# A change to a kernel

A Trainium2 kernel in raw Bass. Each change is traced through the code before it is run; then its result is given, and at the end why.

## The inputs

From the reference program:

~~~python
kernel_name = 'mk_dlrm_tower_d1_rec_r8_4a1598'
~~~

The reference program's inputs, by name, type and shape:

~~~text
r_dense_t: float32 [512, 256]
ids: int32 [512, 26]
tbl_0: float32 [1250, 64]
tbl_1: float32 [125000, 64]
tbl_2: float32 [125000, 64]
tbl_3: float32 [125000, 64]
tbl_4: float32 [1250, 64]
tbl_5: float32 [12500, 64]
tbl_6: float32 [1250, 64]
tbl_7: float32 [1000, 64]
tbl_8: float32 [12500, 64]
tbl_9: float32 [12500, 64]
tbl_10: float32 [1000, 64]
tbl_11: float32 [1000, 64]
tbl_12: float32 [1000, 64]
tbl_13: float32 [12500, 64]
tbl_14: float32 [1000, 64]
tbl_15: float32 [12500, 64]
tbl_16: float32 [12500, 64]
tbl_17: float32 [1250, 64]
tbl_18: float32 [1250, 64]
tbl_19: float32 [1250, 64]
tbl_20: float32 [1000, 64]
tbl_21: float32 [12500, 64]
tbl_22: float32 [1000, 64]
tbl_23: float32 [1250, 64]
tbl_24: float32 [1000, 64]
tbl_25: float32 [1000, 64]
W_top1: float32 [768, 512]
b_top1: float32 [512]
W_top2: float32 [512, 256]
b_top2: float32 [256]
W_top3: float32 [256, 1]
L0_rec_Wd: float32 [128, 256]
L0_rec_gd: float32 [128]
L0_rec_bd: float32 [128]
L0_rec_Ws: float32 [128, 64]
L0_rec_gs: float32 [128]
L0_rec_bs: float32 [128]
L0_rec_Wsi: float32 [32, 26]
L0_rec_gsi: float32 [32]
L0_rec_bsi: float32 [32]
L0_rec_Wl: float32 [512, 528]
L0_rec_gl: float32 [512]
L0_rec_bl: float32 [512]
~~~

## The kernel

This version passes the check below.

~~~python
from contextlib import ExitStack
import concourse.bass as bass
from concourse import mybir
F32 = mybir.dt.float32
F32R = mybir.dt.float32r
BF16 = mybir.dt.bfloat16
I32 = mybir.dt.int32
ALU = mybir.AluOpType
ACT = mybir.ActivationFunctionType
AX_X = mybir.AxisListType.X
P = 128
B = 512
N = 26
D = 64
E = 128
PR = 32
DD = 256
MAXD, DIMS = 512, 384
H1, H2 = 512, 256
EPS = 1e-5
BB = P // PR
R = BB * N
GT = 4
GB = BB * GT
KS = 8
TB = GB * KS
TILES = B // TB
G_LAG, S_LAG, Y_LAG, YN_LAG, Z_LAG = 1, 2, 3, 4, 5
OUTPUTS, NORMALISE, LAYER1, LAYER2, LAYER3 = 14, 18, 18, 22, 23
OUTPUT_PARTS = (0, 1, 9, 18, 27)
LAYER1_PARTS = (0, 2, 8, 14, 20)
ACT_SPREAD = ((8, 0, (0, 1)), (9, 0, (2, 3)), (12, 1, (0, 1)), (13, 1, (2,)))
DVE_SPREAD = ((13, 1, (3,)),)
SPLIT = (11, 14)
LAST_ACT_SPREAD = ((8, 0, (0, 1)), (9, 0, (2, 3)), (12, 1, (0, 1)))
LAST_DVE_SPREAD = ((12, 1, (2, 3)),)
LAST_SPLIT = (10, 13)
FILL = ()
BACK = LAYER3 // KS
STEPS = (TILES - 2) * KS + LAYER3 + 1
QC = 8
YW = PR + 2
NSPLIT = 9
COLS = {}
def _cols():
    at = 0
    for name, width in [("wsi", PR), ("gs", 1), ("gd", 1), ("bd", 1), ("gp", 1), ("bp", 1), ("gq", QC + 1),
                        ("bq", QC), ("gl", 3), ("bl", 3), ("b1", 4), ("b2", 2), ("w3", 2), ("bs", E)]:
        COLS[name] = (at, at + width)
        at += width
    return at
NPAR = _cols()
CC = {}
def _ccols():
    at = 0
    for name, width in [("ident", P), ("centre", P), ("ones", P), ("eps", 1), ("block", BB), ("mp", PR),
                        ("mq", QC * PR), ("split", 6)]:
        CC[name] = (at, at + width)
        at += width
    return at
NCON = _ccols()
def dlrm_program(nc, table, ids, par_d, con_d, ws_d, wd_d, dense_d, wl_d, wx_d, w1_d, w2_d, out):
    with ExitStack() as ctx:
        def sb(name, shape, dt=F32):
            return ctx.enter_context(nc.sbuf_tensor(name, shape, dt))
        def sem(name):
            return ctx.enter_context(nc.semaphore(name))
        par = sb("par", [P, NPAR])
        con = sb("con", [P, NCON])
        idx_all = sb("idx_all", [R, B // BB + 1], I32)
        idx = sb("idx", [R, KS, GT], I32)
        pace = sb("pace", [R, 1], I32)
        ws2 = sb("ws2", [P, P])
        wsc = sb("wsc", [P, P])
        wsg = sb("wsg", [P, P])
        wst = sb("wst", [P, P])
        wst_hi = sb("wst_hi", [P, P], F32R)
        wst_lo = sb("wst_lo", [P, P], F32R)
        gram = sb("gram", [P, P])
        wsic = sb("wsic", [P, PR])
        fold = sb("fold", [R, BB, PR])
        wd = sb("wd", [P, 2, E])
        dense = sb("dense", [P, 2, B])
        wl_raw = sb("wl_raw", [P, QC + 1, MAXD])
        wl_part = sb("wl_part", [P, 2, MAXD])
        wl_last = sb("wl_last", [P, MAXD])
        wl_hi = sb("wl_hi", [P, QC + 1, MAXD], F32R)
        wl_lo = sb("wl_lo", [P, QC + 1, MAXD], F32R)
        w1 = sb("w1", [P, 5, H1])
        w2 = sb("w2", [P, 4, H2])
        bs_row = sb("bs_row", [NSPLIT, E], BF16)
        sw_row = sb("sw_row", [NSPLIT, GB, PR], BF16)
        split_in = sb("split_in", [NSPLIT, E + PR])
        split_rest = sb("split_rest", [NSPLIT, 2, E + PR])
        split_part = sb("split_part", [NSPLIT, 3, E + PR], BF16)
        split_sel = sb("split_sel", [NSPLIT, 2, E + PR])
        mean = sb("mean", [P, 8])
        wl_mean = sb("wl_mean", [P, QC + 1])
        wl_bias = sb("wl_bias", [P, QC + 1])
        wl_pass = sb("wl_pass", [P, MAXD])
        fold_mean = sb("fold_mean", [P, 4])
        gg = sb("gg", [P, QC + 1])
        sel = sb("sel", [P, QC, PR + 1])
        sel2 = sb("sel2", [P, QC, PR])
        xt = sb("xt", [P, B])
        xrow = sb("xrow", [P, 4, E])
        xsq = sb("xsq", [P, E])
        xvar = sb("xvar", [P, 4])
        xstd = sb("xstd", [P, 4])
        xrstd = sb("xrstd", [P, 4])
        emb = sb("emb", [R, KS, GT * D])
        embt = sb("embt", [P, 2, 2 * R])
        prod = sb("prod", [R, GT, D])
        evar = sb("evar", [R, 2, GT])
        estd = sb("estd", [R, 2, GT])
        erstd = sb("erstd", [R, 2, GT])
        embs = sb("embs", [R, 2, GT * D])
        smat = sb("smat", [P, 2, GB * PR], F32R)
        ysq = sb("ysq", [P, GB, PR])
        yvar = sb("yvar", [P, 2, GB])
        ystd = sb("ystd", [P, 2, GB])
        yrstd = sb("yrstd", [P, 2, GB])
        yn = sb("yn", [P, 2, GB, YW])
        zs = sb("zs", [P, B // GB, GT, YW])
        feat = sb("feat", [P, QC + 1, B])
        feat_hi = sb("feat_hi", [P, QC + 1, TB], F32R)
        feat_lo = sb("feat_lo", [P, QC + 1, TB], F32R)
        zsq = sb("zsq", [P, MAXD])
        zvar = sb("zvar", [P, 1])
        zstd = sb("zstd", [P, 1])
        zrstd = sb("zrstd", [P, 1])
        zrow = sb("zrow", [P, 3, P])
        zn = sb("zn", [P, 3, TB])
        h1 = sb("h1", [P, 4, TB])
        h2 = sb("h2", [P, 2, TB])
        y_out = sb("y_out", [1, B])
        def pb(name):
            return ctx.enter_context(nc.psum_tensor(name, [P, 512], F32))
        ps_t, ps_g, ps_s, ps_z, ps_a, ps_b = (pb(f"ps_{n}") for n in "tgszab")
        ps_y = [pb(f"ps_y{n}") for n in range(2)]
        tail_zt = (ps_t, ps_g, ps_s)
        tail_l1 = (ps_y[0], ps_y[1], ps_b, ps_z)
        tail_l2 = (ps_t, ps_g)
        def pv(name, rows=P):
            a, b = COLS[name]
            return par[0:rows, a:b]
        def cv(name, rows=P):
            a, b = CC[name]
            return con[0:rows, a:b]
        ids_in, par_in, con_in, ws_in = sem("ids_in"), sem("par_in"), sem("con_in"), sem("ws_in")
        dense_in, wd_in, wx_in, w1_in, w2_in = sem("dense_in"), sem("wd_in"), sem("wx_in"), sem("w1_in"), sem("w2_in")
        wl_in = [sem(f"wl_in{n}") for n in range(4)]
        emb_in = [sem(f"emb_in{k}") for k in range(KS)]
        out_done = sem("out_done")
        idx_done = sem("idx_done")
        cleared = sem("cleared")
        chain = sem("chain")
        ones_set, table_warm = sem("ones_set"), sem("table_warm")
        wsc_mm, gram_mm, wst_mm, sw_mm = sem("wsc_mm"), sem("gram_mm"), sem("wst_mm"), sem("sw_mm")
        fold_done = sem("fold_done")
        wsic_done, wsc_done, wsg_done = sem("wsic_done"), sem("wsc_done"), sem("wsg_done")
        wd_done, group_weights, rows_done = sem("wd_done"), sem("group_weights"), sem("rows_done")
        x_mm, xvar_done, xstd_done, xrow_done = sem("x_mm"), sem("xvar_done"), sem("xstd_done"), sem("xrow_done")
        xt_mm, xt_done, xsum_mm, xsum_done = sem("xt_mm"), sem("xt_done"), sem("xsum_mm"), sem("xsum_done")
        sel_done, fold_mm, wsum_done, wl_bias_done = sem("sel_done"), sem("fold_mm"), sem("wsum_done"), sem("wl_bias_done")
        fold_mean_done, wl_split = sem("fold_mean_done"), sem("wl_split")
        feat_hi_done, feat_lo_done = sem("feat_hi_done"), sem("feat_lo_done")
        wl_scaled, wl_folded = sem("wl_scaled"), sem("wl_folded")
        t_done, embt_done, quad_done, evar_done = sem("t_done"), sem("embt_done"), sem("quad_done"), sem("evar_done")
        estd_done, embs_done, s_done = sem("estd_done"), sem("embs_done"), sem("s_done")
        smat_hi, smat_lo = sem("smat_hi"), sem("smat_lo")
        y_done, ysq_done, yvar_done, ystd_done = sem("y_done"), sem("ysq_done"), sem("yvar_done"), sem("ystd_done")
        prod_done, erstd_done, yrstd_done, zrstd_done = sem("prod_done"), sem("erstd_done"), sem("yrstd_done"), sem("zrstd_done")
        yn_done, z_done, zs_done = sem("yn_done"), sem("z_done"), sem("zs_done")
        feat_act, feat_dve = sem("feat_act"), sem("feat_dve")
        wl_done, zsq_done, zrow_done, zt_mm = sem("wl_done"), sem("zsq_done"), sem("zrow_done"), sem("zt_mm")
        zstd_done, zn_done, l1_done, h1_done = sem("zstd_done"), sem("zn_done"), sem("l1_done"), sem("h1_done")
        h1_dve, h2_dve = sem("h1_dve"), sem("h2_dve")
        l2_done, h2_done, l3_done, y_ready = sem("l2_done"), sem("h2_done"), sem("l3_done"), sem("y_ready")
        block = ctx.enter_context(nc.Block())
        def wait(eng, s, value):
            if not isinstance(value, int) or value > 0:
                eng.wait_ge(s, value)
        def has(s):
            return not isinstance(s, int) or 0 <= s < TILES * KS
        def at(s, n):
            return isinstance(s, int) and s == n
        def tile_work(i, k, works, last_works=()):
            for pieces, first, end in ((works, 0, TILES - 1), (last_works, TILES - 1, TILES)):
                for offset, work in pieces:
                    t = i - offset // KS
                    if offset % KS == k and (first <= t < end if isinstance(t, int) else first == 0):
                        work(t)
        def spread(eng, copy, t, half, blocks, done):
            wait(eng, zs_done, KS * t + 4 * (half + 1))
            src = zs[:, bass.ds(KS * t + 4 * half, 4), :, :].rearrange("p k r c -> p c (k r)")
            dst = feat[:, :, bass.ds(TB * t + TB // 2 * half, TB // 2)].rearrange("p c (m j) -> p c m j", j=BB)
            for u in blocks:
                n = QC + 1 if u < 2 else QC
                for j in range(BB):
                    last = copy(dst[u * PR:(u + 1) * PR, 0:n, :, j], src[j * PR:(j + 1) * PR, u:u + 4 * (n - 1) + 1:4, :])
            last.then_inc(done, 1)
        def run_steps(eng, step):
            for i in range(BACK):
                for k in range(KS):
                    step(i, k)
            with eng.Fori(BACK, TILES) as i:
                for k in range(KS):
                    step(i, k)
            for s in range(TILES * KS, STEPS):
                step(s // KS, s % KS)
        @block.sync
        def _(sp):
            sp.dma_start(idx_all[:, :], ids).then_inc(ids_in, 16)
            sp.dma_start(ws2[:, :], ws_d).then_inc(ws_in, 16)
            sp.dma_start(con[:, :], con_d).then_inc(con_in, 16)
            sp.dma_start(par[:, :], par_d).then_inc(par_in, 16)
            sp.dma_start(wd[:, :, :], wd_d).then_inc(wd_in, 16)
            for n in range(4):
                if n > 1:
                    sp.wait_ge(emb_in[n - 2], 16 * GT)
                if n == 2:
                    sp.dma_start(dense[:, :, :], dense_d).then_inc(dense_in, 16)
                sp.dma_start(wl_raw[:, 2 * n:2 * n + 2, :], wl_d[:, 2 * n:2 * n + 2, :]).then_inc(wl_in[n], 16)
            sp.wait_ge(cleared, 2)
            sp.dma_start(wl_raw[0:PR, QC, :], wx_d).then_inc(wx_in, 16)
            for n in range(2):
                sp.wait_ge(emb_in[2 + n], 16 * GT)
                cs = slice(3 * n, 3 + 2 * n)
                sp.dma_start(w1[:, cs, :], w1_d[:, cs, :]).then_inc(w1_in, 16)
            sp.wait_ge(emb_in[4], 16 * GT)
            sp.dma_start(w2[:, :, :], w2_d).then_inc(w2_in, 16)
            sp.wait_ge(y_ready, TILES)
            sp.dma_start(out, y_out[0:1, :]).then_inc(out_done, 16)
            sp.wait_ge(out_done, 16)
        @block.gpsimd
        def _(pool):
            nc.gpsimd.memset(gram[:, :], 0.0).then_inc(cleared, 1)
            nc.gpsimd.memset(wl_raw[:, QC, :], 0.0).then_inc(cleared, 1)
            nc.gpsimd.memset(feat[:, QC, :], 0.0).then_inc(cleared, 1)
            nc.gpsimd.memset(wl_last[:, :], 0.0).then_inc(cleared, 1)
            pool.wait_ge(ids_in, 16)
            base = idx_all[:, B // BB:B // BB + 1]
            def gather_tile(i):
                for k in range(KS):
                    if k % 4 == 0:
                        wait(pool, embs_done, KS * i - KS + k + 4)
                        nc.gpsimd.tensor_tensor(idx[:, k:k + 4, :].rearrange("p k t -> p (k t)"),
                                                idx_all[:, bass.ds(KS * GT * i + k * GT, 4 * GT)],
                                                base.to_broadcast([R, 4 * GT]), ALU.add).then_inc(idx_done, 1)
                        pool.wait_ge(idx_done, 2 * i + k // 4 + 1)
                        nc.gpsimd.tensor_tensor(pace[:, :], base, base, ALU.add)
                    for t in range(GT):
                        nc.gpsimd.indirect_dma_start(
                            emb[:, k, t * D:(t + 1) * D], None, table,
                            bass.IndirectOffsetOnAxis(ap=idx[:, k, t:t + 1], axis=0)
                        ).then_inc(emb_in[k], 16)
            gather_tile(0)
            with pool.Fori(1, TILES) as i:
                gather_tile(i)
        @block.tensor
        def _(pe):
            mm = nc.tensor.matmul
            pe.wait_ge(con_in, 16)
            pe.wait_ge(ws_in, 16)
            mm(ps_t[:, 0:P], cv("centre"), ws2[:, :], start=True, stop=True).then_inc(wsc_mm, 1)
            pe.wait_ge(wsc_done, 1)
            mm(ps_g[:, 0:P], wsc[:, :], wsc[:, :], start=True, stop=True).then_inc(gram_mm, 1)
            pe.wait_ge(wsg_done, 1)
            nc.tensor.transpose(ps_s[:, 0:P], wsg[:, :], cv("ident")).then_inc(wst_mm, 1)
            pe.wait_ge(wsic_done, 1)
            mm(ps_z[0:NSPLIT, 0:PR], con[0:N, CC["ones"][0]:CC["ones"][0] + NSPLIT], wsic[0:N, :],
               start=True, stop=True).then_inc(sw_mm, 1)
            def x_project():
                pe.wait_ge(wd_done, 1)
                pe.wait_ge(dense_in, 16)
                for m in range(4):
                    for c in range(2):
                        last = mm(ps_a[:, m * E:(m + 1) * E], dense[:, c, m * P:(m + 1) * P], wd[:, c, :],
                                  start=c == 0, stop=c == 1)
                last.then_inc(x_mm, 1)
            def x_transpose():
                pe.wait_ge(xrow_done, 1)
                for m in range(4):
                    last = nc.tensor.transpose(ps_b[:, m * P:(m + 1) * P], xrow[:, m, :], cv("ident"))
                last.then_inc(xt_mm, 1)
            def x_sum():
                pe.wait_ge(xt_done, 1)
                mm(ps_b[0:1, :], con[:, CC["ones"][0]:CC["ones"][0] + 1], xt[:, :], start=True, stop=True).then_inc(xsum_mm, 1)
            def fold_bsi(chunks):
                if chunks[0] == 0:
                    pe.wait_ge(sel_done, 1)
                pe.wait_ge(wl_in[chunks[0] // 2], 16)
                for c in chunks:
                    last = mm(ps_a[0:PR + 1, :], sel[:, c, :], wl_raw[:, c, :], start=c == 0, stop=c == QC - 1)
                if c == QC - 1:
                    last.then_inc(fold_mm, 1)
                    pe.wait_ge(xsum_done, 1)
                    pe.wait_ge(wx_in, 16)
                    mm(ps_b[0:1, :], par[0:PR, COLS["bp"][0]:COLS["bp"][1]], wl_raw[0:PR, QC, :],
                       start=True, stop=True).then_inc(fold_mm, 1)
            first_steps = {1: x_project, 2: x_transpose, 3: lambda: (x_sum(), fold_bsi((0, 1))),
                           **{3 + n: (lambda n=n: fold_bsi((2 * n, 2 * n + 1))) for n in range(1, 4)}}
            products = [(w, feat_hi, c) for c in range(QC + 1) for w in (wl_hi, wl_lo)]
            low_from = len(products)
            products += [(wl_hi, feat_lo, c) for c in range(QC + 1)]
            def outputs(t, part):
                if part == 0:
                    pe.wait_ge(feat_hi_done, 2 * t + 2)
                    pe.wait_ge(wl_folded, 1)
                    wait(pe, zn_done, t)
                for n in range(OUTPUT_PARTS[part], OUTPUT_PARTS[part + 1]):
                    w, f, c = products[n]
                    if n < low_from:
                        pe.wait_ge(wl_split, c + 1)
                    if n == low_from:
                        pe.wait_ge(feat_lo_done, 2 * t + 2)
                    last = mm(ps_a[:, :], f[:, c, :], w[:, c, :], start=n == 0, stop=n == len(products) - 1)
                if part == 3:
                    last.then_inc(wl_done, 1)
            def z_transpose(t):
                pe.wait_ge(zrow_done, t + 1)
                for c in range(3):
                    last = nc.tensor.transpose(ps_a[:, c * TB:(c + 1) * TB], zrow[:, c, :], cv("ident"))
                last.then_inc(zt_mm, 1)
            layer1_products = [(o, c) for o in range(4) for c in (3, 4, 0, 1, 2)]
            def layer1(t, part):
                if part == 0:
                    pe.wait_ge(w1_in, 32)
                    wait(pe, y_ready, t)
                for n in range(LAYER1_PARTS[part], LAYER1_PARTS[part + 1]):
                    o, c = layer1_products[n]
                    if n == 2:
                        pe.wait_ge(zn_done, t + 1)
                    rhs = zn[:, c, :] if c < 3 else dense[:, c - 3, bass.ds(TB * t, TB)]
                    last = mm(ps_b[:, o * TB:(o + 1) * TB], w1[:, c, o * P:(o + 1) * P], rhs, start=c == 3, stop=c == 2)
                if part == 3:
                    last.then_inc(l1_done, 1)
            def layer2(t):
                pe.wait_ge(h1_done, t + 1)
                pe.wait_ge(w2_in, 16)
                for o in range(2):
                    for c in range(4):
                        last = mm(ps_b[:, o * TB:(o + 1) * TB], w2[:, c, o * P:(o + 1) * P], h1[:, c, :],
                                  start=c == 0, stop=c == 3)
                last.then_inc(l2_done, 1)
            def layer3(t):
                pe.wait_ge(h2_done, t + 1)
                for c in range(2):
                    last = mm(ps_b[0:1, 2 * TB:3 * TB], par[:, COLS["w3"][0] + c:COLS["w3"][0] + c + 1], h2[:, c, :],
                              start=c == 0, stop=c == 1)
                last.then_inc(l3_done, 1)
            def step(i, k):
                s = KS * i + k
                if has(s):
                    wait(pe, embt_done, s)
                    for n in range(FILL[s] if isinstance(s, int) and s < len(FILL) else 0):
                        mm(ps_t[:, 2 * P:3 * P], cv("ident"), cv("ident"), start=True, stop=True)
                    pe.wait_ge(emb_in[k], 16 * GT * i + 16 * GT)
                    for h in range(2):
                        last = nc.tensor.transpose(ps_t[:, h * R:(h + 1) * R], emb[:, k, h * P:(h + 1) * P],
                                                   con[0:R, CC["ident"][0]:CC["ident"][0] + R])
                    last.then_inc(t_done, 1)
                g, slot = s - G_LAG, (k - G_LAG) % 2
                if has(g):
                    if at(g, 0):
                        pe.wait_ge(group_weights, 1)
                    pe.wait_ge(embt_done, g + 1)
                    wait(pe, prod_done, g)
                    for h in range(2):
                        last = mm(ps_g[0:R, h * P:(h + 1) * P], embt[:, slot, h * R:(h + 1) * R], gram[:, :],
                                  start=True, stop=True)
                    last.then_inc(quad_done, 1)
                g, slot = s - S_LAG, (k - S_LAG) % 2
                if has(g):
                    if at(g, 0):
                        pe.wait_ge(fold_done, 1)
                    pe.wait_ge(embs_done, g + 1)
                    wait(pe, smat_lo, g)
                    for h in range(2):
                        last = mm(ps_s[:, h * P:(h + 1) * P], embs[:, slot, h * P:(h + 1) * P],
                                  fold[:, :, :], start=True, stop=True)
                    last.then_inc(s_done, 1)
                g, slot = s - Y_LAG, (k - Y_LAG) % 2
                if has(g):
                    if at(g, 0):
                        pe.wait_ge(rows_done, 1)
                    pe.wait_ge(smat_lo, g + 1)
                    wait(pe, yn_done, g - 1)
                    mm(ps_y[slot][:, :], bs_row[:, :], sw_row[:, :, :], start=True, stop=False)
                    mm(ps_y[slot][:, :], wst_hi[:, :], smat[:, slot, :], start=False, stop=False)
                    mm(ps_y[slot][:, :], wst_lo[:, :], smat[:, slot, :], start=False, stop=True).then_inc(y_done, 1)
                g, slot = s - Z_LAG, (k - Z_LAG) % 2
                if has(g):
                    pe.wait_ge(yn_done, g + 1)
                    wait(pe, zs_done, g)
                    for b in range(GB):
                        j, r = b % BB, b // BB
                        last = mm(ps_z[j * PR:(j + 1) * PR, r * YW:(r + 1) * YW], yn[:, slot, b, 0:PR], yn[:, slot, b, :],
                                  start=True, stop=True)
                    last.then_inc(z_done, 1)
                tile_work(i, k, ((LAYER2, layer2),))
                parts = [(OUTPUTS + n, lambda t, n=n: outputs(t, n)) for n in range(4)]
                tile_work(i, k, parts, parts)
                tile_work(i, k, [(NORMALISE, z_transpose)] + [(LAYER1 + n, lambda t, n=n: layer1(t, n)) for n in range(4)]
                          + [(LAYER3, layer3)])
                if isinstance(s, int) and s in first_steps:
                    first_steps[s]()
            run_steps(pe, step)
            def last_tile():
                t = TILES - 1
                def dense_part(o):
                    for c in (3, 4):
                        mm(tail_l1[o][:, 0:TB], w1[:, c, o * P:(o + 1) * P], dense[:, c - 3, TB * t:TB * (t + 1)],
                           start=c == 3, stop=False)
                for part in range(STEPS - OUTPUTS - t * KS, 4):
                    outputs(t, part)
                pe.wait_ge(y_ready, t)
                for o in range(4):
                    dense_part(o)
                for c in range(3):
                    pe.wait_ge(zrow_done, t + c + 1)
                    nc.tensor.transpose(tail_zt[c][:, 0:TB], zrow[:, c, :], cv("ident")).then_inc(zt_mm, 1)
                for c in range(3):
                    pe.wait_ge(zn_done, t + c + 1)
                    for o in range(4):
                        last = mm(tail_l1[o][:, 0:TB], w1[:, c, o * P:(o + 1) * P], zn[:, c, :], start=False, stop=c == 2)
                        if c == 2:
                            last.then_inc(l1_done, 1)
                for c in range(4):
                    if c % 2:
                        pe.wait_ge(h1_dve, (c + 1) // 2)
                    else:
                        pe.wait_ge(h1_done, t + c // 2 + 1)
                    for o in range(2):
                        last = mm(tail_l2[o][:, 0:TB], w2[:, c, o * P:(o + 1) * P], h1[:, c, :], start=c == 0, stop=c == 3)
                        if c == 3:
                            last.then_inc(l2_done, 1)
                pe.wait_ge(h2_done, t + 1)
                pe.wait_ge(h2_dve, 1)
                for c in range(2):
                    last = mm(ps_a[0:1, 0:TB], par[:, COLS["w3"][0] + c:COLS["w3"][0] + c + 1], h2[:, c, :],
                              start=c == 0, stop=c == 1)
                last.then_inc(l3_done, 1)
            last_tile()
        @block.scalar
        def _(act):
            def eps(rows):
                return con[0:rows, CC["eps"][0]:CC["eps"][1]]
            act.wait_ge(ones_set, 1)
            nc.scalar.activation(xstd[:, 0:1], yn[:, 0, 0, PR + 1:PR + 2], ACT.Sqrt).then_inc(table_warm, 1)
            def x_variance():
                act.wait_ge(x_mm, 1)
                for m in range(4):
                    nc.scalar.activation(xsq[:, :], ps_a[:, m * E:(m + 1) * E], ACT.Square,
                                         accum_out=xvar[:, m:m + 1]).then_inc(xvar_done, 1)
                    act.wait_ge(xvar_done, m + 1)
                act.wait_ge(table_warm, 1)
                nc.scalar.activation(xstd[:, :], xvar[:, :], ACT.Sqrt, bias=eps(P), scale=1.0 / E).then_inc(xstd_done, 1)
            def x_affine():
                act.wait_ge(xt_mm, 1)
                nc.scalar.activation(xt[:, :], ps_b[:, :], ACT.Identity, bias=pv("bd"), scale=pv("gd")).then_inc(xt_done, 1)
            def wl_sums(chunks):
                for c in chunks:
                    if c == QC:
                        act.wait_ge(wx_in, 16)
                    else:
                        act.wait_ge(wl_in[c // 2], 16)
                    wait(act, wsum_done, c)
                    nc.scalar.activation(wl_pass[:, :], wl_raw[:, c, :], ACT.Copy, accum_out=wl_mean[:, c:c + 1]).then_inc(wsum_done, 1)
            def folded_weights():
                act.wait_ge(fold_mean_done, 1)
                act.wait_ge(cleared, 4)
                nc.scalar.activation(wl_last[PR:2 * PR, :], ps_a[0:PR, :], ACT.Identity, bias=fold_mean[0:PR, 2:3], scale=pv("gp", PR))
                nc.scalar.activation(wl_last[2 * PR:2 * PR + 1, :], ps_a[PR:PR + 1, :], ACT.Identity, bias=fold_mean[PR:PR + 1, 2:3])
                nc.scalar.activation(wl_last[3 * PR:3 * PR + 1, :], ps_b[0:1, :], ACT.Identity,
                                     bias=fold_mean[0:1, 3:4]).then_inc(wl_folded, 1)
            def wl_scale(chunks):
                act.wait_ge(wl_bias_done, 1)
                act.wait_ge(cleared, 4)
                for c in chunks:
                    rows, part = (P, wl_part[:, c % 2, :]) if c < QC else (PR, wl_last[0:PR, :])
                    wait(act, wl_split, c - 1 if c < QC else 0)
                    for dst in (part, wl_hi[0:rows, c, :]) if c < QC else (part,):
                        nc.scalar.activation(dst, wl_raw[0:rows, c, :], ACT.Identity,
                                             bias=wl_bias[0:rows, c:c + 1], scale=gg[0:rows, c:c + 1]).then_inc(wl_scaled, 1)
                    if c == QC:
                        act.wait_ge(wl_scaled, 2 * QC + 1)
                        act.wait_ge(wl_folded, 1)
                        nc.scalar.activation(wl_hi[:, c, :], wl_last[:, :], ACT.Copy).then_inc(wl_scaled, 1)
            wl_sums((0, 1, 2, 3))
            first_steps = {0: lambda: wl_sums((4, 5)), 1: lambda: (x_variance(), wl_sums((6,))),
                           2: lambda: (x_affine(), wl_sums((7, 8))), 8: folded_weights,
                           **{s: (lambda c=c: wl_scale((c,))) for c, s in enumerate((3, 4, 5, 6, 7, 11, 12, 14, 15))}}
            def copy(dst, src):
                return nc.scalar.activation(dst, src, ACT.Copy)
            def wait_features(t, half):
                last = isinstance(t, int) and t == TILES - 1
                act.wait_ge(feat_act, len(ACT_SPREAD) * t + (len(LAST_ACT_SPREAD) if half and last else 2 * (half + 1)))
                if half:
                    act.wait_ge(feat_dve, len(DVE_SPREAD) * (t + 1))
                wait(act, wl_done, t)
                act.wait_ge(xsum_done, 1)
            def feat_high(t, half):
                rows = bass.ds(TB * t + TB // 2 * half, TB // 2)
                nc.scalar.activation(feat_hi[:, :, half * TB // 2:(half + 1) * TB // 2], feat[:, :, rows], ACT.Copy).then_inc(feat_hi_done, 1)
            def deviation(t):
                act.wait_ge(wl_done, t + 1)
                nc.scalar.activation(zsq[:, :], ps_a[:, :], ACT.Square, accum_out=zvar[:, :]).then_inc(zsq_done, 1)
                act.wait_ge(zsq_done, t + 1)
                nc.scalar.activation(zstd[:, :], zvar[:, :], ACT.Sqrt, bias=eps(P), scale=1.0 / MAXD).then_inc(zstd_done, 1)
            def normalise(t):
                act.wait_ge(zrstd_done, t + 1)
                nc.scalar.activation(zrow[:, :, :], ps_a[:, 0:DIMS], ACT.Copy, scale=zrstd[:, 0:1]).then_inc(zrow_done, 1)
            def affine_z(c, src):
                gl, bl = COLS["gl"][0] + c, COLS["bl"][0] + c
                return nc.scalar.activation(zn[:, c, :], src, ACT.Identity, bias=par[:, bl:bl + 1], scale=par[:, gl:gl + 1])
            def take_transposed(t):
                act.wait_ge(zt_mm, t + 1)
                for c in range(3):
                    last = affine_z(c, ps_a[:, c * TB:(c + 1) * TB])
                last.then_inc(zn_done, 1)
            def relu1(t):
                act.wait_ge(l1_done, t + 1)
                for o in range(4):
                    last = nc.scalar.activation(h1[:, o, :], ps_b[:, o * TB:(o + 1) * TB], ACT.Relu, bias=par[:, COLS["b1"][0] + o:COLS["b1"][0] + o + 1])
                last.then_inc(h1_done, 1)
            def relu2(t):
                act.wait_ge(l2_done, t + 1)
                for o in range(2):
                    last = nc.scalar.activation(h2[:, o, :], ps_b[:, o * TB:(o + 1) * TB], ACT.Relu,
                                                bias=par[:, COLS["b2"][0] + o:COLS["b2"][0] + o + 1])
                last.then_inc(h2_done, 1)
            def result(t):
                act.wait_ge(l3_done, t + 1)
                nc.scalar.activation(y_out[0:1, bass.ds(TB * t, TB)], ps_b[0:1, 2 * TB:3 * TB], ACT.Copy).then_inc(y_ready, 1)
            def step(i, k):
                s = KS * i + k
                if has(s):
                    act.wait_ge(t_done, s + 1)
                    wait(act, quad_done, s - 1)
                    nc.scalar.activation(embt[:, k % 2, :], ps_t[:, 0:2 * R], ACT.Copy).then_inc(embt_done, 1)
                tile_work(i, k, ((NORMALISE, deviation),))
                tile_work(i, k, *([(offset, lambda t, half=half: wait_features(t, half)) for half, offset in enumerate(steps)]
                                  for steps in (SPLIT, LAST_SPLIT)))
                g, slot = s - YN_LAG, (k - YN_LAG) % 2
                if has(g):
                    act.wait_ge(yvar_done, g + 1)
                    nc.scalar.activation(ystd[:, slot, :], yvar[:, slot, :], ACT.Sqrt, bias=eps(P), scale=1.0 / PR).then_inc(ystd_done, 1)
                tile_work(i, k, *([(offset, lambda t, half=half: feat_high(t, half)) for half, offset in enumerate(steps)]
                                  for steps in (SPLIT, LAST_SPLIT)))
                g, slot = s - S_LAG, (k - S_LAG) % 2
                if has(g):
                    act.wait_ge(s_done, g + 1)
                    wait(act, y_done, g - 1)
                    for h in range(2):
                        nc.scalar.activation(smat[0:D, slot, h * 2 * P:(h + 1) * 2 * P], ps_s[h * D:(h + 1) * D, 0:2 * P],
                                             ACT.Copy).then_inc(smat_hi, 1)
                g, slot = s - G_LAG, (k - G_LAG) % 2
                if has(g):
                    act.wait_ge(evar_done, g + 1)
                    nc.scalar.activation(estd[:, slot, :], evar[:, slot, :], ACT.Sqrt, bias=eps(R), scale=1.0 / E).then_inc(estd_done, 1)
                g, slot = s - Y_LAG, (k - Y_LAG) % 2
                if has(g):
                    act.wait_ge(y_done, g + 1)
                    wait(act, yvar_done, g)
                    nc.scalar.activation(ysq[:, :, :], ps_y[slot][:, :], ACT.Square).then_inc(ysq_done, 1)
                tile_work(i, k, ((NORMALISE, normalise), (LAYER3, relu2)))
                g = s - Z_LAG
                if has(g):
                    act.wait_ge(z_done, g + 1)
                    nc.scalar.activation(zs[:, bass.ds(g, 1), :, :], ps_z[:, 0:GT * YW], ACT.Copy).then_inc(zs_done, 1)
                tile_work(i, k, ((NORMALISE, take_transposed), (LAYER1 + 3, relu1), (LAYER3, result)))
                tile_work(i, k, *([(offset, lambda t, half=half, us=us: spread(act, copy, t, half, us, feat_act))
                                   for offset, half, us in steps] for steps in (ACT_SPREAD, LAST_ACT_SPREAD)))
                if isinstance(s, int) and s in first_steps:
                    first_steps[s]()
            run_steps(act, step)
            def last_tile():
                t = TILES - 1
                deviation(t)
                for c in range(3):
                    act.wait_ge(zt_mm, t + c + 1)
                    affine_z(c, tail_zt[c][:, 0:TB]).then_inc(zn_done, 1)
                for o in (0, 2):
                    act.wait_ge(l1_done, t + o + 1)
                    nc.scalar.activation(h1[:, o, :], tail_l1[o][:, 0:TB], ACT.Relu, bias=par[:, COLS["b1"][0] + o:COLS["b1"][0] + o + 1]).then_inc(h1_done, 1)
                act.wait_ge(l2_done, t + 1)
                nc.scalar.activation(h2[:, 0, :], tail_l2[0][:, 0:TB], ACT.Relu,
                                     bias=par[:, COLS["b2"][0]:COLS["b2"][0] + 1]).then_inc(h2_done, 1)
                act.wait_ge(l3_done, t + 1)
                nc.scalar.activation(y_out[0:1, TB * t:TB * (t + 1)], ps_a[0:1, 0:TB], ACT.Copy).then_inc(y_ready, 1)
            last_tile()
        @block.vector
        def _(dve):
            v = nc.vector
            links = [0]
            def link(ins):
                links[0] += 1
                ins.then_inc(chain, 1)
                dve.wait_ge(chain, links[0])
            v.memset(yn[:, :, :, PR + 1], 1.0).then_inc(ones_set, 1)
            dve.wait_ge(par_in, 16)
            dve.wait_ge(wsc_mm, 1)
            v.tensor_copy(wsc[:, :], ps_t[:, 0:P]).then_inc(wsc_done, 1)
            v.tensor_scalar(wsg[:, :], ps_t[:, 0:P], pv("gs"), None, ALU.mult).then_inc(wsg_done, 1)
            link(v.reduce_sum(mean[:, 0:1], pv("wsi"), AX_X))
            link(v.tensor_scalar(mean[:, 1:2], mean[:, 0:1], 1.0 / PR, None, ALU.mult))
            v.tensor_scalar(wsic[:, :], pv("wsi"), mean[:, 1:2], None, ALU.subtract).then_inc(wsic_done, 1)
            dve.wait_ge(gram_mm, 1)
            dve.wait_ge(cleared, 1)
            for h in range(2):
                last = v.tensor_copy(gram[h * D:(h + 1) * D, h * D:(h + 1) * D], ps_g[h * D:(h + 1) * D, h * D:(h + 1) * D])
            last.then_inc(group_weights, 1)
            dve.wait_ge(wsic_done, 1)
            dve.wait_ge(con_in, 16)
            v.tensor_tensor(fold[:, :, :], wsic[0:R, :].unsqueeze(1).to_broadcast([R, BB, PR]),
                            cv("block", R).unsqueeze(2).to_broadcast([R, BB, PR]), ALU.mult).then_inc(fold_done, 1)
            dve.wait_ge(wd_in, 16)
            link(v.reduce_sum(mean[:, 2:4], wd[:, :, :], AX_X))
            link(v.tensor_scalar(mean[:, 4:6], mean[:, 2:4], 1.0 / E, None, ALU.mult))
            for c in range(2):
                last = v.tensor_scalar(wd[:, c, :], wd[:, c, :], mean[:, 4 + c:5 + c], None, ALU.subtract)
            last.then_inc(wd_done, 1)
            dve.wait_ge(wst_mm, 1)
            link(v.tensor_copy(wst_hi[:, :], ps_s[:, 0:P]))
            v.tensor_tensor(wst_lo[:, :], ps_s[:, 0:P], wst_hi[:, :].bitcast(F32), ALU.subtract)
            v.tensor_copy(split_in[:, 0:E], pv("bs", NSPLIT))
            dve.wait_ge(sw_mm, 1)
            link(v.tensor_copy(split_in[:, E:E + PR], ps_z[0:NSPLIT, 0:PR]))
            link(v.tensor_copy(split_part[:, 0, :], split_in[:, :]))
            link(v.tensor_tensor(split_rest[:, 0, :], split_in[:, :], split_part[:, 0, :], ALU.subtract))
            link(v.tensor_copy(split_part[:, 1, :], split_rest[:, 0, :]))
            link(v.tensor_tensor(split_rest[:, 1, :], split_rest[:, 0, :], split_part[:, 1, :], ALU.subtract))
            link(v.tensor_copy(split_part[:, 2, :], split_rest[:, 1, :]))
            mask = cv("split", NSPLIT)
            sides = ((slice(0, E), 0), (slice(E, E + PR), 3))
            for cols_, m in sides:
                last = v.tensor_scalar(split_sel[:, 0, cols_], split_part[:, 0, cols_], mask[:, m:m + 1], None, ALU.mult)
            link(last)
            for n in range(2):
                for cols_, m in sides:
                    last = v.scalar_tensor_tensor(split_sel[:, 1 - n, cols_], split_part[:, 1 + n, cols_],
                                                  mask[:, m + 1 + n:m + 2 + n], split_sel[:, n, cols_], ALU.mult, ALU.add)
                link(last)
            v.tensor_copy(bs_row[:, :], split_sel[:, 0, 0:E])
            v.tensor_copy(sw_row[:, :, :], split_sel[:, 0, E:E + PR].unsqueeze(1).to_broadcast([NSPLIT, GB, PR])).then_inc(rows_done, 1)
            def x_normalise():
                dve.wait_ge(xstd_done, 1)
                link(v.reciprocal(xrstd[:, :], xstd[:, :]))
                v.tensor_tensor(xrow[:, :, :], ps_a[:, :].rearrange("p (m e) -> p m e", e=E),
                                xrstd[:, :].unsqueeze(2).to_broadcast([P, 4, E]), ALU.mult).then_inc(xrow_done, 1)
            def select():
                mp = cv("mp").unsqueeze(1).to_broadcast([P, QC, PR])
                mq = cv("mq").rearrange("p (c m) -> p c m", c=QC)
                bq = pv("bq")
                v.tensor_scalar(gg[:, :], pv("gq"), pv("gp"), None, ALU.mult)
                v.tensor_scalar(sel[:, :, PR], bq, pv("bp"), float(E), ALU.mult, ALU.mult)
                v.tensor_tensor(sel2[:, :, :], mp, bq.unsqueeze(2).to_broadcast([P, QC, PR]), ALU.mult)
                link(v.tensor_scalar(sel[:, :, 0:PR], mq, pv("bp"), None, ALU.mult))
                v.tensor_tensor(sel[:, :, 0:PR], sel[:, :, 0:PR], sel2[:, :, :], ALU.add).then_inc(sel_done, 1)
            def sum_feature():
                dve.wait_ge(xsum_mm, 1)
                dve.wait_ge(cleared, 3)
                v.memset(feat[2 * PR:2 * PR + 1, QC, :], 1.0)
                v.tensor_copy(feat[3 * PR:3 * PR + 1, QC, :], ps_b[0:1, :]).then_inc(xsum_done, 1)
            def wl_biases():
                dve.wait_ge(wsum_done, QC + 1)
                link(v.tensor_tensor(wl_bias[:, :], wl_mean[:, :], gg[:, :], ALU.mult))
                v.tensor_scalar(wl_bias[:, :], wl_bias[:, :], -1.0 / MAXD, None, ALU.mult).then_inc(wl_bias_done, 1)
            def fold_means():
                dve.wait_ge(fold_mm, 2)
                v.reduce_sum(fold_mean[0:PR + 1, 0:1], ps_a[0:PR + 1, :], AX_X)
                link(v.reduce_sum(fold_mean[0:1, 1:2], ps_b[0:1, :], AX_X))
                v.tensor_scalar(fold_mean[0:PR, 2:3], fold_mean[0:PR, 0:1], pv("gp", PR), -1.0 / MAXD, ALU.mult, ALU.mult)
                v.tensor_scalar(fold_mean[PR:PR + 1, 2:3], fold_mean[PR:PR + 1, 0:1], -1.0 / MAXD, None, ALU.mult)
                v.tensor_scalar(fold_mean[0:1, 3:4], fold_mean[0:1, 1:2], -1.0 / MAXD, None, ALU.mult).then_inc(fold_mean_done, 1)
            def wl_low(c):
                dve.wait_ge(wl_scaled, 2 * c + 2)
                part = wl_part[:, c % 2, :] if c < QC else wl_last[:, :]
                v.tensor_tensor(wl_lo[:, c, :], part, wl_hi[:, c, :].bitcast(F32), ALU.subtract).then_inc(wl_split, 1)
            first_steps = {1: x_normalise, 2: lambda: (select(), wl_biases()), 4: lambda: (sum_feature(), wl_low(0)),
                           5: lambda: wl_low(1), 6: lambda: wl_low(2), 7: fold_means, 8: lambda: wl_low(3), 9: lambda: wl_low(4),
                           12: lambda: wl_low(5), 14: lambda: wl_low(6), 15: lambda: (wl_low(7), wl_low(8))}
            def feat_low(t, half):
                dve.wait_ge(feat_hi_done, 2 * t + half + 1)
                part = slice(half * TB // 2, (half + 1) * TB // 2)
                rows = bass.ds(TB * t + TB // 2 * half, TB // 2)
                v.tensor_tensor(feat_lo[:, :, part], feat[:, :, rows], feat_hi[:, :, part].bitcast(F32),
                                ALU.subtract).then_inc(feat_lo_done, 1)
            def invert_deviation(t):
                dve.wait_ge(zstd_done, t + 1)
                v.reciprocal(zrstd[:, :], zstd[:, :]).then_inc(zrstd_done, 1)
            def step(i, k):
                s = KS * i + k
                g, slot, ring = s - G_LAG, (k - G_LAG) % 2, (k - G_LAG) % KS
                rows = emb[:, ring, :].rearrange("p (t d) -> p t d", d=D)
                if has(g):
                    dve.wait_ge(quad_done, g + 1)
                    v.tensor_tensor(prod[:, :, :], ps_g[0:R, 0:GT * D].rearrange("p (t d) -> p t d", d=D), rows, ALU.mult).then_inc(prod_done, 1)
                    dve.wait_ge(prod_done, g + 1)
                    v.reduce_sum(evar[:, slot, :], prod[:, :, :], AX_X).then_inc(evar_done, 1)
                tile_work(i, k, ((NORMALISE, invert_deviation),))
                g, slot = s - YN_LAG, (k - YN_LAG) % 2
                if has(g):
                    dve.wait_ge(ystd_done, g + 1)
                    wait(dve, z_done, g - 1)
                    v.reciprocal(yrstd[:, slot, :], ystd[:, slot, :]).then_inc(yrstd_done, 1)
                    if at(g, 0):
                        dve.wait_ge(xt_done, 1)
                    v.tensor_copy(yn[:, slot, :, PR], xt[:, bass.ds(GB * g, GB)])
                    dve.wait_ge(yrstd_done, g + 1)
                    v.tensor_tensor(yn[:, slot, :, 0:PR], ps_y[slot][:, :].rearrange("p (g q) -> p g q", q=PR),
                                    yrstd[:, slot, :].unsqueeze(2).to_broadcast([P, GB, PR]), ALU.mult).then_inc(yn_done, 1)
                g, slot = s - S_LAG, (k - S_LAG) % 2
                if has(g):
                    for h in range(2):
                        dve.wait_ge(smat_hi, 2 * g + h + 1)
                        part = smat[:, slot, h * 2 * P:(h + 1) * 2 * P]
                        last = v.tensor_tensor(part[D:2 * D, :], ps_s[h * D:(h + 1) * D, 0:2 * P], part[0:D, :].bitcast(F32), ALU.subtract)
                    last.then_inc(smat_lo, 1)
                tile_work(i, k, *([(offset, lambda t, half=half: feat_low(t, half)) for half, offset in enumerate(steps)]
                                  for steps in (SPLIT, LAST_SPLIT)))
                g, slot = s - G_LAG, (k - G_LAG) % 2
                if has(g):
                    dve.wait_ge(estd_done, g + 1)
                    v.reciprocal(erstd[:, slot, :], estd[:, slot, :]).then_inc(erstd_done, 1)
                    dve.wait_ge(erstd_done, g + 1)
                    wait(dve, s_done, g - 1)
                    v.tensor_tensor(embs[:, slot, :].rearrange("p (t d) -> p t d", d=D), rows,
                                    erstd[:, slot, :].unsqueeze(2).to_broadcast([R, GT, D]), ALU.mult).then_inc(embs_done, 1)
                g, slot = s - Y_LAG, (k - Y_LAG) % 2
                if has(g):
                    dve.wait_ge(ysq_done, g + 1)
                    v.reduce_sum(yvar[:, slot, :], ysq[:, :, :], AX_X).then_inc(yvar_done, 1)
                tile_work(i, k, *([(offset, lambda t, half=half, us=us: spread(dve, v.tensor_copy, t, half, us, feat_dve))
                                   for offset, half, us in steps] for steps in (DVE_SPREAD, LAST_DVE_SPREAD)))
                if isinstance(s, int) and s in first_steps:
                    first_steps[s]()
            run_steps(dve, step)
            def last_tile():
                t = TILES - 1
                invert_deviation(t)
                dve.wait_ge(zrstd_done, t + 1)
                for c in range(3):
                    v.tensor_scalar(zrow[:, c, :], ps_a[:, c * P:(c + 1) * P], zrstd[:, :], None, ALU.mult).then_inc(zrow_done, 1)
                for o in (1, 3):
                    dve.wait_ge(l1_done, t + o + 1)
                    v.tensor_scalar(h1[:, o, :], tail_l1[o][:, 0:TB], par[:, COLS["b1"][0] + o:COLS["b1"][0] + o + 1], 0.0, ALU.add, ALU.max).then_inc(h1_dve, 1)
                dve.wait_ge(l2_done, t + 2)
                v.tensor_scalar(h2[:, 1, :], tail_l2[1][:, 0:TB], par[:, COLS["b2"][0] + 1:COLS["b2"][0] + 2], 0.0,
                                ALU.add, ALU.max).then_inc(h2_dve, 1)
            last_tile()
def kernel(**inputs):
    import numpy as np
    import concourse.bacc as bacc
    from concourse.bass_utils import run_bass_kernel_spmd as run
    a = {n: np.asarray(x) for n, x in inputs.items()}
    tables = [a[f"tbl_{n}"] for n in range(N)]
    starts = np.concatenate([[0], np.cumsum([t.shape[0] for t in tables])[:-1]]).astype(np.int32)
    def cols(x, n):
        return x.reshape(n, P).T
    par = np.zeros((P, NPAR), np.float32)
    def put(name, x):
        c0, c1 = COLS[name]
        par[:x.shape[0], c0:c1] = x
    gsi, bsi = a["L0_rec_gsi"], a["L0_rec_bsi"]
    put("wsi", np.tile(a["L0_rec_Wsi"].T, (BB, 1)))
    put("gs", cols(a["L0_rec_gs"], 1))
    put("gd", cols(a["L0_rec_gd"], 1))
    put("bd", cols(a["L0_rec_bd"], 1))
    put("gp", np.tile(gsi, 4)[:, None])
    put("bp", np.tile(bsi, 4)[:, None])
    put("gq", np.concatenate([np.repeat(gsi.reshape(QC, 4).T, PR, axis=0), np.ones((P, 1), np.float32)], axis=1))
    put("bq", np.repeat(bsi.reshape(QC, 4).T, PR, axis=0))
    put("gl", cols(a["L0_rec_gl"][:DIMS], 3))
    put("bl", cols(a["L0_rec_bl"][:DIMS], 3))
    put("b1", cols(a["b_top1"], 4))
    put("b2", cols(a["b_top2"], 2))
    put("w3", cols(a["W_top3"][:, 0], 2))
    put("bs", np.tile(a["L0_rec_bs"], (NSPLIT, 1)))
    con = np.zeros((P, NCON), np.float32)
    rows = np.arange(P)
    def const(name, x):
        c0, c1 = CC[name]
        con[:x.shape[0], c0:c1] = x
    const("ident", np.eye(P))
    const("centre", np.eye(P) - 1.0 / E)
    const("ones", np.ones((P, P)))
    const("eps", np.full((P, 1), EPS))
    const("block", rows[:R, None] // N == np.arange(BB))
    const("mp", rows[:, None] % PR == np.arange(PR))
    const("mq", (rows[:, None, None] // PR + 4 * np.arange(QC)[:, None] == np.arange(PR)).reshape(P, -1))
    const("split", np.concatenate([rows[:NSPLIT, None] // 3 == np.arange(3), rows[:NSPLIT, None] % 3 == np.arange(3)], 1))
    wl = np.zeros((4, PR, QC, MAXD), np.float32)
    wlt = a["L0_rec_Wl"].T
    for p in range(PR):
        for q in range(p):
            wl[q % 4, p, q // 4] = wlt[(p + 1) * p // 2 + q + 1]
    wx = wlt[[(p + 1) * p // 2 for p in range(PR)]]
    w1 = a["W_top1"]
    arrays = {
        "table": np.concatenate(tables, axis=0),
        "ids": np.concatenate([a["ids"].reshape(B // GB, 2, 2, R).transpose(3, 0, 2, 1).reshape(R, B // BB),
                               np.tile(starts, BB)[:, None]], axis=1),
        "par": par,
        "con": con,
        "ws": np.concatenate([a["L0_rec_Ws"]] * 2, axis=1),
        "wd": a["L0_rec_Wd"].T.reshape(2, P, E).transpose(1, 0, 2),
        "dense": a["r_dense_t"].T.reshape(2, P, B).transpose(1, 0, 2),
        "wl": wl.reshape(P, QC, MAXD),
        "wx": wx,
        "w1": np.concatenate([w1[:DIMS], w1[MAXD:]]).reshape(5, P, H1).transpose(1, 0, 2),
        "w2": a["W_top2"].reshape(4, P, H2).transpose(1, 0, 2),
    }
    arrays = {n: np.ascontiguousarray(x) for n, x in arrays.items()}
    nc = bacc.Bacc("TRN2", target_bir_lowering=False, num_devices=1)
    args = [nc.dram_tensor(f"in_{n}", x.shape, mybir.dt.from_np(x.dtype), kind="ExternalInput").ap() for n, x in arrays.items()]
    out = nc.dram_tensor("out", (1, B), F32, kind="ExternalOutput").ap()
    dlrm_program(nc, *args, out)
    r = run(nc, [{f"in_{n}": x for n, x in arrays.items()}], core_ids=[0])
    return r.results[0]["out"].reshape(B, 1)
~~~

## The check

Each version is built for the chip and then run in the instruction-level simulator with its race detector on. The run must end, and the outputs must be finite and agree with the reference within bounds. A version can fail by a data race, a semaphore race, a deadlock, NaN or inf, wrong values, a read of memory that it has not written, or a refusal by the build. The simulator fills memory that was never written with NaN and refuses most reads of bytes that still belong to an earlier tile.

## Change 1, to the kernel above

~~~diff
--- before.py
+++ after.py
@@ -490,7 +490,7 @@
                         nc.scalar.activation(wl_hi[:, c, :], wl_last[:, :], ACT.Copy).then_inc(wl_scaled, 1)
             wl_sums((0, 1, 2, 3))
             first_steps = {0: lambda: wl_sums((4, 5)), 1: lambda: (x_variance(), wl_sums((6,))),
-                           2: lambda: (x_affine(), wl_sums((7, 8))), 8: folded_weights,
+                           2: lambda: (x_affine(), wl_sums((7, 8))), 10: folded_weights,
                            **{s: (lambda c=c: wl_scale((c,))) for c, s in enumerate((3, 4, 5, 6, 7, 11, 12, 14, 15))}}
             def copy(dst, src):
                 return nc.scalar.activation(dst, src, ACT.Copy)
@@ -556,6 +556,7 @@
                     for h in range(2):
                         nc.scalar.activation(smat[0:D, slot, h * 2 * P:(h + 1) * 2 * P], ps_s[h * D:(h + 1) * D, 0:2 * P],
                                              ACT.Copy).then_inc(smat_hi, 1)
+                tile_work(i, k, ((NORMALISE, normalise),))
                 g, slot = s - G_LAG, (k - G_LAG) % 2
                 if has(g):
                     act.wait_ge(evar_done, g + 1)
@@ -565,7 +566,7 @@
                     act.wait_ge(y_done, g + 1)
                     wait(act, yvar_done, g)
                     nc.scalar.activation(ysq[:, :, :], ps_y[slot][:, :], ACT.Square).then_inc(ysq_done, 1)
-                tile_work(i, k, ((NORMALISE, normalise), (LAYER3, relu2)))
+                tile_work(i, k, ((LAYER3, relu2),))
                 g = s - Z_LAG
                 if has(g):
                     act.wait_ge(z_done, g + 1)
@@ -698,9 +699,9 @@
                 if has(g):
                     dve.wait_ge(quad_done, g + 1)
                     v.tensor_tensor(prod[:, :, :], ps_g[0:R, 0:GT * D].rearrange("p (t d) -> p t d", d=D), rows, ALU.mult).then_inc(prod_done, 1)
+                    tile_work(i, k, ((NORMALISE, invert_deviation),))
                     dve.wait_ge(prod_done, g + 1)
                     v.reduce_sum(evar[:, slot, :], prod[:, :, :], AX_X).then_inc(evar_done, 1)
-                tile_work(i, k, ((NORMALISE, invert_deviation),))
                 g, slot = s - YN_LAG, (k - YN_LAG) % 2
                 if has(g):
                     dve.wait_ge(ystd_done, g + 1)
~~~

### Trace

1. The diff, in order.
 - ACT `first_steps`: `folded_weights` moves from step 8 to step 10 (`ps_a`, `ps_b`, `wl_last`, `wl_folded`).
 - ACT `step`: `normalise` moves from after the `ysq` activation to between the `smat` and `estd` pieces (`ps_a`, `zrstd`, `zrow`, `zrstd_done`, `zrow_done`). The third hunk keeps only `(LAYER3, relu2)` at the old place.
 - DVE `step`: `tile_work(... invert_deviation)` moves up between `prod` and its wait, and now sits inside `if has(g):` with `g = s - G_LAG` (`zstd`, `zrstd`, `zstd_done`, `zrstd_done`).

2. Constants. BB = 128 // 32 = 4, GB = 16, TB = 128, TILES = 4, and BACK = 23 // 8 = 2. STEPS = 2*8 + 23 + 1 = 40. `run_steps` traces s = 0..15 with plain integers, s = 16..31 in `Fori(2, 4)`, and s = 32..39 with plain integers again.

3. `folded_weights` at step 10: is key 10 taken, or does a waiter stand before it? The `wl_scale` keys are 3, 4, 5, 6, 7, 11, 12, 14 and 15, so 10 is free. `wl_folded` is awaited by PE `outputs(0, 0)` at s = 14 and by ACT in `wl_scale((8,))` at step 15, both later than 10. Its own waits, `fold_mean_done` 1 (DVE step 7) and `cleared` 4, do not depend on ACT steps 8 to 10.

4. Can `ps_a` or `ps_b` be overwritten between steps 8 and 10? After `fold_bsi`, the next PE writer of `ps_a` is `outputs`, which holds on `pe.wait_ge(wl_folded, 1)`. `ps_b` is next written by `layer1` at s = 18, later on the same PE queue. `wl_last[0:PR]` is written at step 15 and occupies other rows. The later position is covered.

5. `normalise` earlier on ACT, in the loop at s = 18 (i = 2, k = 2, t = 0). ACT order is `embt`, `deviation(0)`, `ystd`, `smat`, `normalise(0)`, `estd`. `normalise` waits for `zrstd_done >= 1`. DVE at that step runs `prod` (g = 17), then `invert_deviation(0)`, which waits for `zstd_done >= 1`; ACT gave that in `deviation(0)`, earlier in its stream. Could DVE `prod` depend on ACT work behind `normalise`? It needs `quad_done` 18, and PE needs `embt_done` 18 from s = 17. There is no cycle here.

6. Operands at that trip. `zrstd` is read only after `zrstd_done`; the overwrite for tile t+1 waits for `zstd_done` t+2, issued on ACT after a `zrow_done` chain through PE and `take_transposed` of tile t. `zrow` is overwritten only after `zt_mm` for the previous tile was awaited by `take_transposed`. `prod` is still awaited through `prod_done` before `reduce_sum`. Middle trip s = 26 (t = 1) is the same with counts 2.

7. Now the guard on DVE. `tile_work` fires for NORMALISE = 18 at s = 8t + 18, for t = 0, 1, 2 (`first <= t < end`, end = TILES - 1 = 3). Those are s = 18, 26 and 34. In the `Fori`, `has(s)` returns true because s is not an int, so t = 0 and t = 1 are emitted.

8. At s = 34, is the call still reached? i = 4, k = 2, s = 34 is a plain int and g = 33. `has` tests `0 <= s < TILES * KS`, that is 33 < 32, which is false. The `if has(g):` body is skipped, and `invert_deviation(2)` is never emitted. Before the change the call stood outside the guard.

9. The consequence on ACT. At s = 34 `deviation(2)` and then `normalise(2)` are emitted outside any guard, and `normalise(2)` holds `act.wait_ge(zrstd_done, 3)`. Increments of `zrstd_done`: one each for t = 0 and t = 1, and one from `last_tile`, where `invert_deviation(3)` runs. So the third can come only from `last_tile`.

10. Can `last_tile` supply it? `invert_deviation(3)` first holds `dve.wait_ge(zstd_done, 4)`. `zstd_done` stands at 3 after `deviation(2)`; the fourth is ACT's `deviation(3)` in its own `last_tile`, behind `normalise(2)` in ACT's stream. DVE does not even get there: at s = 34, g = 31 of `Y_LAG` waits for `ysq_done` 32, whose ACT instruction now stands after `normalise(2)`. PE follows, since `z_transpose(2)` waits for `zrow_done` 3. SP waits for `y_ready` 4 for ever.

11. Weighing. The moved reads and writes up to s = 33 are ordered by the waits traced, so no race is found ahead of s = 34. The missing third increment is fixed when the code is unrolled and holds on every schedule. ACT is expected to stop at `normalise(2)` with `zrstd_done` at 2, with DVE, PE and SP waiting behind it: a deadlock.

Verdict before the run: it deadlocks (chance of passing: 2 in 100).

### Result

The version deadlocked.

~~~text
DeadlockException: Deadlock detected!
simulate(): machine quiescent with 13 timeline(s) still parked — deadlock:
  Core 0: ACT waits for DVE, DVE waits for ACT.
  The program has branches, so an instruction said to be still to come may never run.
  Core 0: ACT is stuck at I-2559 (Activation, kernel.py:514): zrstd_done (Sem172) is 2 and must be >= 3. DVE I-3455 (Reciprocal, kernel.py:694) would add 1, but comes 14 instructions after I-3436, where DVE is stuck.
  Core 0: DVE is stuck at I-3436 (TensorReduce, kernel.py:736): ysq_done (Sem166) is 31 and must be >= 32. ACT I-2562 (Activation, kernel.py:568) would add 1, but comes 2 instructions after I-2559, where ACT is stuck.
  Core 0: PE is stuck at I-1361 (Matmult, kernel.py:324): zrow_done (Sem180) is 2 and must be >= 3. ACT I-2559 (Activation, kernel.py:514) would add 1, but ACT is stuck at it; 3 more instructions would add to it.
  Core 0: PL is stuck at I-3480 (EventSemaphore): barrier_Pool_Activation_PE_DVE_SP_gather (Sem96) is 0 and must be >= 4. ACT I
~~~

## Trying a fix

Steps 8 to 10 found it: at s = 34 `if has(g):` is false and skips `invert_deviation(2)`, so `zrstd_done` (Sem172) stays at 2 and ACT I-2559 needs 3. DVE I-3436 needs ACT I-2562 behind it, and PE I-1361 needs `zrow_done` 3. The call must leave the guard.

~~~diff
--- before.py
+++ after.py
@@ -700,5 +700,6 @@
                     dve.wait_ge(quad_done, g + 1)
                     v.tensor_tensor(prod[:, :, :], ps_g[0:R, 0:GT * D].rearrange("p (t d) -> p t d", d=D), rows, ALU.mult).then_inc(prod_done, 1)
-                    tile_work(i, k, ((NORMALISE, invert_deviation),))
+                tile_work(i, k, ((NORMALISE, invert_deviation),))
+                if has(g):
                     dve.wait_ge(prod_done, g + 1)
                     v.reduce_sum(evar[:, slot, :], prod[:, :, :], AX_X).then_inc(evar_done, 1)
~~~

The guard closes after `prod` and reopens for its wait, so `invert_deviation` is emitted at s = 18, 26 and 34 and keeps its new place. At s = 34 it waits for `zstd_done` 3, which `deviation(2)` gives before `normalise(2)`, and raises `zrstd_done` to 3. `last_tile` then makes 4. A second fault could hide in the last tile or in the later `folded_weights`, but its counts and the `ps_a` waits hold, so a pass is expected. Chance of passing: 95 in 100.

The patched version passed the check.

The run confirms the repair in the simulator; the patched version was not run on a chip. It cures the fault: the third increment is emitted again at s = 34, and no wait is loosened or added. Nothing of the change is given up, since `invert_deviation` keeps its place between `prod` and its wait. The other hunks are untouched and ran together with the patch.

## Why change 1 failed

The rule comes from the code: for each wait that is emitted, enough increments must be emitted that can run before the wait is passed. Before the change both `normalise` and `invert_deviation` stood outside every `has` guard, under the same `tile_work` condition. A chip would hang too (not run): the waits cannot be met, and the Trainium skill's page "Debugging Trainium Hangs" lists unsatisfiable semaphore waits as a usual cause.

The trace in hindsight. The decisive step is 8, where the guard is evaluated at s = 34; steps 9 and 10 hold as well and carry the missing increment to the other engines.

The patched version leaves `folded_weights` at step 10 and `normalise` before `estd`, and it passed, which agrees with steps 3 to 6 within the simulator. The moved `normalise` decides only where DVE stops. With it in its old place DVE would likely get past its `ysq_done` wait and stop one step later, at s = 35, where its `YN_LAG` piece, g = 31, needs `ystd_done` 32, which ACT would add only after `normalise(2)` (not run).

To carry over. When a call with its own firing condition is moved under another guard in a pipelined loop, evaluate both conditions at every trip, those unrolled before and after the loop included, and count the increments that are still emitted against the waits on them.
